# A change to a kernel

A Trainium2 kernel in raw Bass. Each change is traced through the code before it is run; then its result is given, and at the end why.

## The inputs

The reference program's inputs, by name, type and shape:

~~~text
x: float32 [8192, 128]
adj: float32 [8192, 8192]
L0_gnn_W: float32 [128, 128]
L0_gnn_B: float32 [128]
L0_ffn_gate_w: float32 [128, 16]
L0_ffn_gate_b: float32 [16]
L0_ffn_w1: float32 [16, 128, 256]
L0_ffn_b1: float32 [16, 256]
L0_ffn_w2: float32 [16, 256, 128]
L0_ffn_b2: float32 [16, 128]
L0_ffn_gamma: float32 [128]
L0_ffn_beta: float32 [128]
~~~

## The kernel

This version passes the check below. Parts that the changes do not touch are left out, as marked.

~~~python
import math
import concourse.bass as bass
from concourse import mybir
from contextlib import ExitStack
F32 = mybir.dt.float32
I32 = mybir.dt.int32
U32 = mybir.dt.uint32
ALU = mybir.AluOpType
ACT = mybir.ActivationFunctionType
AX = mybir.AxisListType
P = 128
EPS = 1e-5
TINY = 1e-18
PEAK = math.exp(-2.0)
def gnn_moe_kernel(nc, x, adj, gnn_w, gnn_b, gate_w, gate_b, w1, b1, w2, b2, gamma, beta, out):
    N, D = x.shape
    E, _, F = w1.shape
    FT = F // P
    K = 2
    TB = 4
    ROWS = TB * P
    GROUPS = N // ROWS
    JC = 512
    CHUNKS = N // JC
    RING = 8
    PAIRS = JC // (2 * P)
    PPG = CHUNKS * PAIRS
    STEPS = GROUPS * PPG
    WSLOTS = 3
    TSLOTS = 3
    X_PARTS = RING // 2
    BEHIND = 2
    PARTS_OF = GROUPS // X_PARTS
    SQUARE_LEAD, LOG_LEAD, MASK_LEAD = 2, 3, 4
    assert PAIRS == 2 and CHUNKS % RING == 0 and RING % 2 == 0
    BATCHES = (8, 6, 2)
    TILES = (2, 2, 1)
    UR = [t * P for t in TILES]
    UW = max(UR)
    FIRST = [sum(BATCHES[:b]) for b in range(len(BATCHES) + 1)]
    assert FIRST[-1] == GROUPS
    REGION = [n * ROWS + u for n, u in zip(BATCHES, UR)]
    BASE = [sum(E * r + u for r, u in zip(REGION[:b], UR)) for b in range(len(BATCHES) + 1)]
    UNITS = [K * n * ROWS // u + E for n, u in zip(BATCHES, UR)]
    UNIT0 = [sum(UNITS[:b]) for b in range(len(BATCHES) + 1)]
    NU = UNIT0[-1]
    MOST = max(UNITS)
    KB = K * TB
    W1, W2, B2, B1 = 0, F, F + FT * D, F + FT * D + D
    BLOB = B1 + FT
    adj_v = adj.rearrange("(g b p) j -> p g b j", b=TB, p=P)
    out_v = out.rearrange("(g b p) d -> p g b d", b=TB, p=P)
    x_v = x.rearrange("(t p) d -> p t d", p=P)
    rows_in = nc.dram_tensor("rows_in", [BASE[-1], D], F32).ap()
    rows_out = [nc.dram_tensor(f"rows_out{b}", [n * UR[b], D], F32).ap() for b, n in enumerate(UNITS)]
    y_kept = nc.dram_tensor("y_kept", [GROUPS, P, TB * D], F32).ap()
    ctx = ExitStack()
    with ctx:
        def sb(name, shape, dt=F32):
            return ctx.enter_context(nc.sbuf_tensor(name, shape, dt))
        def sem(name):
            return ctx.enter_context(nc.semaphore(name))
        chunk = sb("chunk", [P, RING, TB, JC])
        wT = sb("wT", [P, WSLOTS, 2 * ROWS])
        msg = sb("msg", [P, N // P, D])
        xs = sb("xs", [P, N // P, D])
        blobs = sb("blobs", [P, E, BLOB])
# ... lines 68 to 72 left out
        beta_bc = sb("beta_bc", [P, D])
        ident = sb("ident", [P, P])
        ones = sb("ones", [P, P])
        before = sb("before", [P, P])
        eps = sb("eps", [P, 1])
        zeros = sb("zeros", [P, UW // P * D])
        pool_carrier = sb("pool_carrier", [1, 3])
        iota_e = sb("iota_e", [P, E])
# ... lines 81 to 84 left out
        y = sb("y", [P, TB, D])
        yT = sb("yT", [P, ROWS])
        accT = yT
        stats = sb("stats", [P, TB, 6])
# ... lines 89 to 97 left out
        idxf = sb("idxf", [P, TB, K])
        dv = sb("dv", [P, TB])
        ed = sb("ed", [P, TB])
        share = sb("share", [P, N // P, K])
        hot = sb("hot", [P, K, TB, E])
        both = sb("both", [P, TB, E])
        rank = sb("rank", [P, TB, E])
        picked = sb("picked", [P, K, TB, E])
        rowf = sb("rowf", [P, K, TB])
        row_now = sb("row_now", [P, K, TB], I32)
        row_all = sb("row_all", [P, GROUPS, KB])
        row_back = sb("row_back", [P, GROUPS, KB], I32)
        nexts = sb("nexts", [P, E])
        ends = sb("ends", [1, len(BATCHES), E], I32)
        count = sb("count", [P, E])
        units_of = sb("units_of", [P, E])
        units_to = sb("units_to", [P, E])
        moves = sb("moves", [P, E])
        move = sb("move", [P, max(BATCHES) * KB])
        unit_e = sb("unit_e", [1, MOST])
        unit_s = sb("unit_s", [1, MOST])
        work = sb("work", [P, max(MOST * E, max(BATCHES) * KB * (E - 1))])
        e_tab = sb("e_tab", [1, NU], I32)
        r_tab = sb("r_tab", [1, NU], I32)
        SLOTS, RIN, RT, HT, RO, BACK, ZS, FIN = 4, 8, 3, 3, 4, 4, 3, 2
        ring = chunk[:, :, :, :].rearrange("p r b j -> p (r b j)")
        def carve(start, n, width):
            return [ring[:, start + i * width:start + (i + 1) * width] for i in range(n)]
        slots = carve(0, SLOTS, BLOB)
        RIN_AT = SLOTS * BLOB
        RT_AT = RIN_AT + RIN * UW
        HT_AT = RT_AT + RT * UW
        RO_AT = HT_AT + HT * FT * UW
        HALF = RING // 2 * TB * JC
        rin = carve(RIN_AT, RIN, UW)
        rT = carve(RT_AT, RT, UW)
        hT = carve(HT_AT, HT, FT * UW)
        ro = carve(RO_AT, RO, UW)
        assert RO_AT + RO * UW <= HALF
        back = [t.rearrange("p (k d) -> p k d", k=KB) for t in carve(HALF, BACK, KB * D)]
        zs = [t.rearrange("p (b d) -> p b d", b=TB) for t in carve(HALF + BACK * KB * D, ZS, ROWS)]
        fin = [t.rearrange("p (b d) -> p b d", b=TB) for t in carve(HALF + BACK * KB * D + ZS * ROWS, FIN, ROWS)]
        tp = [ctx.enter_context(nc.psum_tensor(f"tp{i}", [P, 2 * ROWS], F32)) for i in range(TSLOTS)]
        acc = ctx.enter_context(nc.psum_tensor("acc", [P, ROWS], F32))
        misc = ctx.enter_context(nc.psum_tensor("misc", [P, ROWS], F32))
        T_BANK, H_BANK, O_BANK = [tp[(STEPS - i) % TSLOTS] for i in (3, 2, 1)]
        t_bank = [T_BANK[:, i * ROWS:i * ROWS + UW] for i in range(2)]
        h_bank = [H_BANK[:, i * ROWS:i * ROWS + FT * UW] for i in range(2)]
        o_bank = [O_BANK[:, i * ROWS:i * ROWS + UW] for i in range(2)]
        loaded = [sem(f"chunk_loaded{i}") for i in range(RING)]
        gate_in = sem("gate_in")
        weights_in = sem("weights_in")
        x_in = sem("x_in")
        x_part = [sem(f"x_part{i}") for i in range(X_PARTS)]
        mean_full = sem("mean_full")
        centred = sem("centred")
        scaled = sem("scaled")
        masked = sem("masked")
        logged = sem("logged")
        inverted = sem("inverted")
        squared = sem("squared")
        turned = sem("turned")
        weighted = sem("weighted")
        added = sem("added")
        accT_out = sem("accT_out")
        blank = sem("blank")
        zeros_ok = sem("zeros_ok")
        const_ok = sem("const_ok")
        vec = sem("vector_step")
        mv_ready = sem("mv_ready")
        lnv_ready = sem("lnv_ready")
        guessed = sem("guessed")
        rs_ready = sem("rs_ready")
# ... lines 171 to 185 left out
        idx_ready = sem("idx_ready")
        rin_full = [sem(f"rin_full{i}") for i in range(RIN)]
        rin_turned = sem("rin_turned")
        rT_ready = sem("rT_ready")
        slot_full = sem("slot_full")
        hid_full = sem("hid_full")
        hT_ready = sem("hT_ready")
        o_full = sem("o_full")
        ro_ready = sem("ro_ready")
        ro_out = [sem(f"ro_out{i}") for i in range(RO)]
        back_in = [sem(f"back_in{i}") for i in range(BACK)]
        back_free = sem("back_free")
        z_in = [sem(f"z_in{i}") for i in range(ZS)]
        fin_ready = sem("fin_ready")
        stored = [sem(f"stored{i}") for i in range(FIN)]
        block = ctx.enter_context(nc.Block())
        AT_ONCE = 16
        GATE_DMAS, EXPERT_DMAS = 4, 4 + FT
        POOL_CONSTS = 7 + len(BATCHES)
        CONSTS = POOL_CONSTS + 1
        MISC = 4
        SETUP_MISC = 2
        def batch_at(i):
            return max(b for b in range(len(BATCHES)) if UNIT0[b] <= i)
        GATE_PACE = 1
        TABLE_AT, PADS_AT = 28, 47
        TAIL_TABLES = len(BATCHES) - 1
        COMBINE_WAIT, COMBINE_PACE, COMBINE_LONG = 8, 6, 10
        starts = []
        for b, n in enumerate(BATCHES):
            for _ in range(n):
                at = UNIT0[b + 1] + COMBINE_WAIT
                pace = COMBINE_PACE if starts and UR[batch_at(starts[-1])] > P else COMBINE_LONG
                starts.append(max(at, starts[-1] + pace) if starts else at)
        LAST = starts[-1] + COMBINE_LONG + 2
        def batch_of(u):
            return max(b for b in range(len(BATCHES)) if UNIT0[b] <= u)
        def row(t):
            return t.rearrange("(a d) -> a d", a=1).partition_broadcast(P)
        def rows(t, g):
            return t[:, g * TB:(g + 1) * TB, :] if len(t.shape) == 3 else t[:, g * TB:(g + 1) * TB]
        @block.sync
        def _(sp):
            def load(g, c):
                sp.dma_start(chunk[:, c % RING, :, :],
                             adj_v[:, g, :, c * JC:(c + 1) * JC]).then_inc(loaded[c % RING], 16)
# ... lines 232 to 239 left out
            expert_parts = ((blobs[:, :, W1:W1 + F], w1.rearrange("e h f -> h e f")),
                            (blobs[:, :, W2:W2 + D], w2[:, 0:P, :].rearrange("e f h -> f e h")),
                            (blobs[:, :, W2 + D:W2 + 2 * D], w2[:, P:2 * P, :].rearrange("e f h -> f e h")),
                            *[(blobs[:, :, B1 + t:B1 + t + 1], b1[:, t * P:(t + 1) * P].rearrange("e p -> p e").unsqueeze(2))
                              for t in range(FT)],
                            (blobs[:, :, B2:B2 + D],
                             b2.rearrange("(a e) d -> a e d", a=1).partition_broadcast(P).rearrange("p a e d -> p (a e) d")))
            def load_gate_weights():
                for dst, src in ((gws[:, :], gate_w), (gb_bc[:, :], row(gate_b)),
                                 (gamma_bc[:, :], row(gamma)), (beta_bc[:, :], row(beta))):
                    sp.dma_start(dst, src).then_inc(gate_in, 16)
            def load_expert_part(i):
                dst, src = expert_parts[i]
                with nc.allow_non_contiguous_dma(reason="the columns of the hidden bias, once"):
                    sp.dma_start(dst, src).then_inc(weights_in, 16)
            def store_y(g):
                sp.wait_ge(ln_ready, g + 1)
                sp.dma_start(y_kept[g, :, :], y[:, :, :].rearrange("p b d -> p (b d)")).then_inc(y_stored, 16)
            region_ends, unit_rows = {}, {}
            def pad(b, e):
                if e == 0:
                    sp.wait_ge(ends_ready, b + 1)
                    sp.wait_ge(zeros_ok, 2)
                    _, values = nc.values_load_multi_w_load_instructions(
                        ends[0:1, b, :], engines=[mybir.EngineType.SP], min_val=0, max_val=BASE[-1] - UW,
                        skip_runtime_bounds_check_because="a region's start plus the rows counted in it")
                    region_ends.update(zip(range(E), values))
                sp.dma_start(rows_in[bass.ds(region_ends[e], UR[b]), :].rearrange("(p t) d -> p (t d)", t=TILES[b]),
                             zeros[:, 0:UR[b]]).then_inc(padded, 16)
            for g in range(GROUPS):
                for c in range(CHUNKS):
                    if g == GROUPS - 1 and c + RING >= CHUNKS:
                        break
                    sp.wait_ge(turned, (g * CHUNKS + c + 1) * PAIRS)
                    n = c + RING
                    load(g + n // CHUNKS, n % CHUNKS)
                    if g == 0 and c == CHUNKS // 2:
                        load_gate_weights()
                    if g == 1 and c % 2 == 0 and c // 2 < EXPERT_DMAS:
# ... lines 279 to 285 left out
            def load_rows(u):
# ... lines 287 to 298 left out
                if u >= RIN:
                    sp.wait_ge(rin_turned, u - RIN + 1)
                sp.dma_start(rin[u % RIN][:, 0:UR[b]],
                             rows_in[bass.ds(unit_rows[u], UR[b]), :].rearrange("(p t) d -> p (t d)", t=TILES[b])
                             ).then_inc(rin_full[u % RIN], 16)
            def store_rows(u):
                b = batch_of(u)
                sp.wait_ge(ro_ready, u + 1)
                at = (u - UNIT0[b]) * UR[b]
                sp.dma_start(rows_out[b][at:at + UR[b], :].rearrange("(p t) d -> p (t d)", t=TILES[b]),
                             ro[u % RO][:, 0:UR[b]]).then_inc(ro_out[u % RO], 16)
            def load_z(g):
                if g == 0:
                    sp.wait_ge(y_stored, (GROUPS - 1) * 16)
                if g == GROUPS - 1:
                    sp.wait_ge(y_stored, GROUPS * 16)
                if g >= ZS:
                    sp.wait_ge(fin_ready, g - ZS + 1)
                sp.dma_start(zs[g % ZS].rearrange("p b d -> p (b d)"), y_kept[g, :, :]).then_inc(z_in[g % ZS], 16)
            def store_out(g):
                sp.wait_ge(fin_ready, g + 1)
                sp.dma_start(out_v[:, g, :, :], fin[g % FIN]).then_inc(stored[g % FIN], 16)
            sp.wait_ge(turned, (GROUPS - 1) * PPG + PPG - RING // 2 * PAIRS)
            for u in range(RIN):
                load_rows(u)
            sp.wait_ge(turned, STEPS)
            for i in range(LAST + 2):
                if 1 <= i <= NU:
                    store_rows(i - 1)
                if i + RIN < NU:
                    load_rows(i + RIN)
                if i == 9 * GATE_PACE:
                    store_y(GROUPS - 1)
                if 0 <= i - PADS_AT < E:
                    pad(len(BATCHES) - 1, i - PADS_AT)
                for g in range(GROUPS):
                    if i == starts[g] - COMBINE_PACE:
                        load_z(g)
                    if i == starts[g] + COMBINE_LONG + 1:
                        store_out(g)
            for i in range(FIN):
                sp.wait_ge(stored[i], GROUPS // FIN * 16)
        @block.gpsimd
        def _(pool):
            pool.memset(ident[:, :], 0.0).then_inc(blank, 1)
            pool.memset(before[:, :], 1.0).then_inc(blank, 1)
            pool.memset(ones[:, :], 1.0).then_inc(const_ok, 1)
            pool.memset(eps[:, :], EPS).then_inc(const_ok, 1)
            pool.wait_ge(blank, 2)
            pool.affine_select(out=ident[:, :], in_=ident[:, :], compare_op=ALU.not_equal, fill=1.0,
                               base=0, pattern=[[-1, P]], channel_multiplier=1).then_inc(const_ok, 1)
            pool.affine_select(out=before[:, :], in_=before[:, :], compare_op=ALU.is_gt, fill=0.0,
# ... lines 351 to 366 left out
            def carry():
                pool.tensor_tensor(pool_carrier[0:1, 0:1], pool_carrier[0:1, 1:2], pool_carrier[0:1, 2:3],
                                   ALU.mult).then_inc(carried, 1)
            for g in range(GROUPS):
# ... lines 371 to 374 left out
                for k in range(K):
                    for b in range(TB):
                        pool.indirect_dma_start(
                            rows_in, bass.IndirectOffsetOnAxis(row_now[:, k, b:b + 1].bitcast(U32), 0),
                            y[:, b, :], None).then_inc(scattered, 16)
            def results_there(b):
                for i in range(RO):
                    pool.wait_ge(ro_out[i], UNIT0[b + 1] // RO * 16)
            for b, n in enumerate(BATCHES):
                for g in range(FIRST[b], FIRST[b + 1]):
                    pool.wait_ge(carried, GROUPS + g)
                    if g == FIRST[b]:
                        results_there(b)
                        pool.wait_ge(idx_ready, b + 1)
                    if g >= BACK:
                        pool.wait_ge(back_free, g - BACK + 1)
                    carry()
                    for kb in range(KB):
                        pool.indirect_dma_start(
                            back[g % BACK][:, kb, :], None, rows_out[b],
                            bass.IndirectOffsetOnAxis(row_back[:, g, kb:kb + 1].bitcast(U32), 0)).then_inc(back_in[g % BACK], 16)
        @block.scalar
        def _(act):
            act.preload_act_table_set("natural_log_exp_and_others")
            act.sem_inc(weighted, WSLOTS)
            act.wait_ge(const_ok, CONSTS)
            def slot(c):
                return chunk[:, c % RING, :, :]
            def log(g, c):
                act.wait_ge(masked, g * CHUNKS + c + 1)
                act.activation(slot(c), slot(c), ACT.Ln, bias=TINY).then_inc(logged, 1)
            def invert(g, c):
                act.wait_ge(logged, g * CHUNKS + c + 1)
                act.activation(slot(c), slot(c), ACT.Exp, scale=-1.0).then_inc(inverted, 1)
            def weigh(g, m):
                act.wait_ge(turned, g * PPG + m + 1)
                act.wait_ge(added, g * PPG + m + 1)
                act.activation(wT[:, (g * PPG + m) % WSLOTS, :], tp[(g * PPG + m) % TSLOTS][:, :], ACT.Exp, scale=-2.0).then_inc(weighted, 1)
            def guess(j, i):
                act.wait_ge(mv_ready, j + 1)
                act.activation(lnv[:, i, :], mv_now[:, i, :, 1], ACT.Ln, bias=eps[:, 0:1]).then_inc(lnv_ready, 1)
                act.wait_ge(lnv_ready, j + 1)
                act.activation(rs[:, i, :], lnv[:, i, :], ACT.Exp, scale=-0.5).then_inc(guessed, 1)
            def gate_slot(g, m):
                if m == 4:
                    guess(GROUPS + g, 0)
                if m == 16:
                    act.wait_ge(diff_ready, g + 1)
                    act.activation(ed[:, :], dv[:, :], ACT.Exp).then_inc(exp_ready, 1)
            def keep_turned(j):
                act.wait_ge(misc_full, j * SETUP_MISC + 1)
                act.activation(yT[:, :], misc[:, :], ACT.Copy).then_inc(misc_read, 1)
            log(0, 0)
            guess(0, 0)
# ... lines 429 to 431 left out
            log(0, 1)
            invert(0, 1)
            keep_turned(1)
            log(0, 2)
            guess(2, 0)
            invert(0, 2)
            for g in range(GROUPS):
                for m in range(PPG):
                    c, k = divmod(m, PAIRS)
                    weigh(g, m)
                    if g == 0 and k == 1 and c + 2 < GROUPS:
                        keep_turned(c + 2)
                    n = c + LOG_LEAD
                    if not (g == GROUPS - 1 and n >= CHUNKS):
                        (log if k == 0 else invert)(g + n // CHUNKS, n % CHUNKS)
                    if g:
                        gate_slot(g - 1, m - BEHIND)
                    elif k == 0 and c + 3 < GROUPS:
                        guess(c + 3, (c + 3) % 2)
            def copy_rows(u):
                act.wait_ge(rin_turned, u + 1)
                if u >= RT:
                    act.wait_ge(hid_full, u - RT + 1)
                n = UR[batch_of(u)]
                act.activation(rT[u % RT][:, 0:n], t_bank[u % 2][:, 0:n], ACT.Copy).then_inc(rT_ready, 1)
            def relu_hidden(u):
                act.wait_ge(hid_full, u + 1)
                if u >= HT:
                    act.wait_ge(o_full, u - HT + 1)
                n = UR[batch_of(u)]
                for t in range(FT):
                    ins = act.activation(hT[u % HT][:, t * n:(t + 1) * n], h_bank[u % 2][:, t * n:(t + 1) * n],
                                         ACT.Relu, bias=slots[u % SLOTS][:, B1 + t:B1 + t + 1])
                ins.then_inc(hT_ready, 1)
            def combine_slot(g, m):
                i = g % 2
                if m == 4:
                    guess(2 * GROUPS + g, i)
                if m == 7:
                    act.wait_ge(rs_ready, g + 1)
                    for b in range(TB):
                        ins = act.activation(zs[g % ZS][:, b, :], zs[g % ZS][:, b, :], ACT.Identity,
                                             bias=shift[:, i, b:b + 1], scale=rs[:, i, b:b + 1])
                    ins.then_inc(zn_ready, 1)
            copy_rows(0)
            copy_rows(1)
            relu_hidden(0)
            for i in range(LAST):
                if i + 2 < NU:
                    copy_rows(i + 2)
                if i + 1 < NU:
                    relu_hidden(i + 1)
                if i % GATE_PACE == 0:
                    gate_slot(GROUPS - 1, i // GATE_PACE)
                for g in range(GROUPS):
                    combine_slot(g, i - starts[g])
        @block.vector
        def _(dve):
            steps = [0]
            def done(ins):
                steps[0] += 1
                ins.then_inc(vec, 1)
            def need():
                dve.wait_ge(vec, steps[0])
            def link(ins):
                done(ins)
                need()
            def slot(c):
                return chunk[:, c % RING, :, :]
            def mask(g, c):
                dve.wait_ge(loaded[c % RING], (g * (CHUNKS // RING) + c // RING + 1) * 16)
                dve.scalar_tensor_tensor(out=slot(c), in0=slot(c), scalar=1.0, in1=slot(c),
                                         op0=ALU.is_lt, op1=ALU.mult).then_inc(masked, 1)
            def square(g, c):
                dve.wait_ge(inverted, g * CHUNKS + c + 1)
                dve.scalar_tensor_tensor(out=slot(c), in0=slot(c), scalar=2.0, in1=slot(c),
                                         op0=ALU.subtract, op1=ALU.mult).then_inc(squared, 1)
            def row_stats(src):
                for b in range(TB):
                    ins = dve.bn_stats(stats[:, b, :], src[:, b, :])
                done(ins)
            def row_moments(i):
                need()
                for b in range(TB):
                    ins = dve.bn_aggr(mv_now[:, i, b, :], stats[:, b, :])
                ins.then_inc(mv_ready, 1)
            def refine(j, i, to):
                dve.wait_ge(guessed, j + 1)
                need()
                link(dve.scalar_tensor_tensor(out=nt[:, :], in0=mv_now[:, i, :, 1], scalar=EPS, in1=rs[:, i, :],
                                              op0=ALU.add, op1=ALU.mult))
                link(dve.tensor_tensor(nt[:, :], nt[:, :], rs[:, i, :], ALU.mult))
                link(dve.tensor_scalar(nt[:, :], nt[:, :], -0.5, 1.5, ALU.mult, ALU.add))
                done(dve.tensor_tensor(to, rs[:, i, :], nt[:, :], ALU.mult))
            dve.sem_inc(misc_read, 1)
            dve.wait_ge(x_in, 2 * 16)
            dve.tensor_scalar(wgs[:, :], wgs[:, :], PEAK, None, ALU.mult).then_inc(scaled, 1)
            dve.tensor_scalar(bg_bc[:, :], bg_bc[:, :], PEAK, None, ALU.mult).then_inc(scaled, 1)
            dve.memset(stats[:, :, :], 0.0).then_inc(const_ok, 1)
            dve.wait_ge(const_ok, CONSTS)
# ... lines 532 to 535 left out
            def norm_stats(j):
                dve.wait_ge(x_part[j // PARTS_OF], 16)
                if j:
                    dve.wait_ge(mv_ready, j)
                row_stats(rows(xs, j))
                row_moments(j % 2)
            def norm_rows(j):
                refine(j, j % 2, rows(rstd, j))
            def keep_messages(j):
                dve.wait_ge(misc_full, j * SETUP_MISC + 2)
                need()
                for b in range(TB):
                    ins = dve.scalar_tensor_tensor(out=rows(msg, j)[:, b, :], in0=misc[:, b * D:(b + 1) * D],
                                                   scalar=rows(rstd, j)[:, b:b + 1], in1=bg_bc[:, :],
                                                   op0=ALU.mult, op1=ALU.add)
                ins.then_inc(misc_read, 1)
            def message_slot(m):
                c, k = divmod(m, PAIRS)
                if k == 0 and c + 3 < GROUPS:
                    norm_stats(c + 3)
                if k == 1 and c + 2 < GROUPS:
                    norm_rows(c + 2)
                    keep_messages(c + 2)
# ... lines 559 to 571 left out
            def gate_sum(g):
                dve.wait_ge(added, (g + 1) * PPG + WSLOTS)
                dve.tensor_copy(accT[:, :], acc[:, :]).then_inc(accT_out, 1)
            def gate_slot(g, m):
                results = SETUP_MISC * GROUPS + g * MISC
# ... lines 577 to 643 left out
                if m == 23:
                    dve.wait_ge(exp_ready, g + 1)
                    done(dve.tensor_scalar(dv[:, :], ed[:, :], 1.0, None, ALU.add))
                if m == 24:
                    need()
# ... lines 649 to 655 left out
            def table_slot(b, m):
                n, most = BATCHES[b], BATCHES[b] * ROWS // UR[b]
                first = region0[:, b, :]
                if m == 0:
# ... lines 660 to 700 left out
                if m == 9:
                    need()
                    dve.tensor_scalar(e_tab[:, now], u_e, float(E - 1), None, ALU.min).then_inc(table_ready, 1)
                    done(dve.tensor_tensor(u_s, unit_no[:, 0:UNITS[b]], u_s, ALU.subtract))
                if m == 10:
# ... lines 706 to 710 left out
                if m == 12:
                    need()
                    dve.tensor_scalar(r_tab[:, now], u_s, float(BASE[b + 1] - UR[b]), None, ALU.min).then_inc(table_ready, 1)
                    done(dve.tensor_scalar(moves[:, :], units_of[:, :], float(UR[b]), -float(REGION[b]), ALU.mult, ALU.add))
                wide = [P, n * KB, E - 1]
# ... lines 716 to 732 left out
            for g in range(GROUPS):
# ... lines 734 to 738 left out
                for m in range(PPG):
                    if g and m == BEHIND:
                        gate_sum(g - 1)
                    c, k = divmod(m, PAIRS)
                    n = c + (MASK_LEAD if k == 0 else SQUARE_LEAD)
                    if not (g == GROUPS - 1 and n >= CHUNKS):
                        (mask if k == 0 else square)(g + n // CHUNKS, n % CHUNKS)
                    if g == 0:
                        message_slot(m)
                    else:
                        gate_slot(g - 1, m - BEHIND)
                    for b in range(TAIL_TABLES):
                        if g == FIRST[b + 1] + 1:
                            table_slot(b, m)
            experts = {}
            def fetch(u):
                b = batch_of(u)
                if u == 0:
                    dve.wait_ge(weights_in, EXPERT_DMAS * 16)
                if u == UNIT0[b]:
                    dve.wait_ge(table_ready, 2 * b + 2)
                if u == UNIT0[b] or u % AT_ONCE == 0:
                    upper = min(u // AT_ONCE * AT_ONCE + AT_ONCE, UNIT0[b + 1])
                    _, values = nc.values_load_multi_w_load_instructions(
                        e_tab[0:1, u:upper], engines=[mybir.EngineType.DVE], min_val=0, max_val=E - 1,
                        skip_runtime_bounds_check_because="a count of experts, clamped to the last one")
                    experts.update(zip(range(u, upper), values))
                if u >= SLOTS:
                    dve.wait_ge(ro_ready, u - SLOTS + 1)
                dve.tensor_copy(slots[u % SLOTS], blobs[:, bass.ds(experts[u], 1), :].rearrange("p a f -> p (a f)")).then_inc(slot_full, 1)
            def add_bias(u):
                dve.wait_ge(o_full, u + 1)
                if u >= RO:
                    dve.wait_ge(ro_out[u % RO], u // RO * 16)
                n, t = UR[batch_of(u)], TILES[batch_of(u)]
                dve.tensor_tensor(ro[u % RO][:, 0:n].rearrange("p (t d) -> p t d", t=t),
                                  o_bank[u % 2][:, 0:n].rearrange("p (t d) -> p t d", t=t),
                                  slots[u % SLOTS][:, B2:B2 + D].unsqueeze(1).to_broadcast([P, t, D]),
                                  ALU.add).then_inc(ro_ready, 1)
            def combine_slot(g, m):
                i, z = g % 2, zs[g % ZS]
                if m == 0:
                    dve.wait_ge(z_in[g % ZS], (g // ZS + 1) * 16)
                    dve.wait_ge(back_in[g % BACK], (g // BACK + 1) * KB * 16)
                if m in (0, 1):
                    if m == 1:
                        need()
                    for b in range(TB):
                        ins = dve.scalar_tensor_tensor(out=z[:, b, :], in0=back[g % BACK][:, m * TB + b, :],
                                                       scalar=rows(share, g)[:, b, m:m + 1], in1=z[:, b, :],
                                                       op0=ALU.mult, op1=ALU.add)
                    done(ins)
                if m == 2:
                    need()
                    dve.sem_inc(back_free, 1)
                    row_stats(z)
                if m == 3:
                    row_moments(i)
                if m == 5:
                    refine(2 * GROUPS + g, i, rs[:, i, :])
                if m == 6:
                    need()
                    dve.scalar_tensor_tensor(out=shift[:, i, :], in0=mv_now[:, i, :, 0], scalar=-1.0, in1=rs[:, i, :],
                                             op0=ALU.mult, op1=ALU.mult).then_inc(rs_ready, 1)
                if m == 8:
                    dve.wait_ge(zn_ready, g + 1)
                    done(dve.tensor_tensor(z, z, gamma_bc[:, :].unsqueeze(1).to_broadcast([P, TB, D]), ALU.mult))
                if m == 9:
                    need()
                    if g >= FIN:
                        dve.wait_ge(stored[g % FIN], g // FIN * 16)
                    dve.tensor_tensor(fin[g % FIN], z, rows(xs, g), ALU.add).then_inc(fin_ready, 1)
            dve.wait_ge(turned, (GROUPS - 1) * PPG + PPG - RING // 2 * PAIRS)
            for u in range(2):
                fetch(u)
            gate_sum(GROUPS - 1)
            for i in range(LAST):
                if 1 <= i <= NU:
                    add_bias(i - 1)
                if i + 2 < NU:
                    fetch(i + 2)
                if i % GATE_PACE == 0:
                    gate_slot(GROUPS - 1, i // GATE_PACE)
                table_slot(len(BATCHES) - 1, i - TABLE_AT)
                for g in range(GROUPS):
                    combine_slot(g, i - starts[g])
        @block.tensor
        def _(pe):
            pe.sem_inc(added, WSLOTS)
            pe.wait_ge(const_ok, CONSTS)
            pe.wait_ge(scaled, 1)
            pe.matmul(misc[:, 0:D], ones[:, :], wgs[:, :], start=True, stop=True).then_inc(mean_full, 1)
            def turn_rows(src):
                for b in range(TB):
                    ins = pe.transpose(misc[:, b * P:(b + 1) * P], src[:, b, :], ident[:, :])
                ins.then_inc(misc_full, 1)
            def message_turn(j):
                pe.wait_ge(misc_read, 1 + j * SETUP_MISC)
                pe.wait_ge(x_part[j // PARTS_OF], 16)
                turn_rows(rows(xs, j))
            def message_products(j):
                pe.wait_ge(misc_read, 1 + j * SETUP_MISC + 1)
                for b in range(TB):
                    ins = pe.matmul(misc[:, b * D:(b + 1) * D], yT[:, b * P:(b + 1) * P], wgs[:, :],
                                    start=True, stop=True)
                ins.then_inc(misc_full, 1)
# ... lines 845 to 848 left out
            def gate_slot(g, m):
                results = 1 + SETUP_MISC * GROUPS + g * MISC
                if m == 1:
                    pe.wait_ge(accT_out, g + 1)
                    pe.wait_ge(misc_read, results)
                    for b in range(TB):
                        ins = pe.transpose(misc[:, b * P:(b + 1) * P], accT[:, b * P:(b + 1) * P], ident[:, :])
                    ins.then_inc(misc_full, 1)
                if m == 7:
                    pe.wait_ge(ln_ready, g + 1)
                    turn_rows(y)
                if m == 10:
                    pe.wait_ge(misc_read, results + 2)
                    for b in range(TB):
                        ins = pe.matmul(misc[:, b * E:(b + 1) * E], yT[:, b * P:(b + 1) * P], gws[:, :],
                                        start=True, stop=True)
                    ins.then_inc(misc_full, 1)
                if m == 17:
                    pe.wait_ge(hot_ready, g + 1)
                    flat = both[:, :, :].rearrange("p b e -> p (b e)")
                    pe.matmul(misc[:, 0:TB * E], before[:, :], flat, start=True, stop=False, skip_group_check=True)
                    for d in range(1, TB):
                        pe.matmul(misc[:, d * E:TB * E], ones[:, :], flat[:, 0:(TB - d) * E], start=False,
                                  stop=(d == TB - 1), skip_group_check=True)
                    for b in range(TB):
                        ins = pe.matmul(misc[:, TB * E:(TB + 1) * E], ones[:, :], flat[:, b * E:(b + 1) * E],
                                        start=(b == 0), stop=(b == TB - 1), skip_group_check=True)
                    ins.then_inc(misc_full, 1)
            def products(g, m):
                pe.wait_ge(weighted, WSLOTS + g * PPG + m + 1)
                if g and m == 0:
                    pe.wait_ge(accT_out, g)
                if g == 0 and m % PAIRS == 0:
                    pe.wait_ge(misc_read, 1 + (m // PAIRS + 1) * SETUP_MISC)
                for k in range(2):
                    n = 2 * m + k
                    ins = pe.matmul(acc[:, :], msg[:, n, :], wT[:, (g * PPG + m) % WSLOTS, k * ROWS:(k + 1) * ROWS],
                                    start=(n == 0), stop=(n == 2 * PPG - 1))
                ins.then_inc(added, 1)
            for g in range(GROUPS):
                if g == 1:
                    pe.wait_ge(gate_in, GATE_DMAS * 16)
                for m in range(PPG):
                    c, k = divmod(m, PAIRS)
                    s = g * PPG + m
                    if k == 0:
                        pe.wait_ge(squared, g * CHUNKS + c + 1)
                    if s >= TSLOTS:
                        pe.wait_ge(weighted, WSLOTS + s + 1 - TSLOTS)
                    for t in range(2):
                        for b in range(TB):
                            j = (2 * k + t) * P
                            ins = pe.transpose(tp[s % TSLOTS][:, t * ROWS + b * P:t * ROWS + (b + 1) * P],
                                               chunk[:, c % RING, b, j:j + P], ident[:, :])
                    ins.then_inc(turned, 1)
                    if s >= BEHIND:
                        products(*divmod(s - BEHIND, PPG))
                    if g == 0 and c + 2 < GROUPS:
                        (message_turn if k == 0 else message_products)(c + 2)
                    if g:
                        gate_slot(g - 1, m - BEHIND)
            for m in range(PPG - BEHIND, PPG):
                products(GROUPS - 1, m)
            def turn_tile(u):
                pe.wait_ge(rin_full[u % RIN], (u // RIN + 1) * 16)
                if u >= 2:
                    pe.wait_ge(rT_ready, u - 1)
                for t in range(TILES[batch_of(u)]):
                    ins = pe.transpose(t_bank[u % 2][:, t * P:(t + 1) * P], rin[u % RIN][:, t * D:(t + 1) * D], ident[:, :])
                ins.then_inc(rin_turned, 1)
            def hidden(u):
                pe.wait_ge(slot_full, u + 1)
                pe.wait_ge(rT_ready, u + 1)
                if u >= 2:
                    pe.wait_ge(hT_ready, u - 1)
                n = UR[batch_of(u)]
                for t in range(FT):
                    ins = pe.matmul(h_bank[u % 2][:, t * n:(t + 1) * n],
                                    slots[u % SLOTS][:, W1 + t * P:W1 + (t + 1) * P], rT[u % RT][:, 0:n],
                                    start=True, stop=True)
                ins.then_inc(hid_full, 1)
            def output(u):
                pe.wait_ge(hT_ready, u + 1)
                if u >= 2:
                    pe.wait_ge(ro_ready, u - 1)
                n = UR[batch_of(u)]
                for r in range(0, n, P):
                    for t in range(FT):
                        ins = pe.matmul(o_bank[u % 2][:, r:r + D], hT[u % HT][:, t * n + r:t * n + r + P],
                                        slots[u % SLOTS][:, W2 + t * D:W2 + (t + 1) * D],
                                        start=(t == 0), stop=(t == FT - 1))
                ins.then_inc(o_full, 1)
            turn_tile(0)
            turn_tile(1)
            hidden(0)
            for i in range(NU):
                if i + 2 < NU:
                    turn_tile(i + 2)
                if i + 1 < NU:
                    hidden(i + 1)
                output(i)
                if i % GATE_PACE == 0:
                    gate_slot(GROUPS - 1, i // GATE_PACE)
_INS = ['x', 'adj', 'L0_gnn_W', 'L0_gnn_B', 'L0_ffn_gate_w', 'L0_ffn_gate_b', 'L0_ffn_w1', 'L0_ffn_b1',
        'L0_ffn_w2', 'L0_ffn_b2', 'L0_ffn_gamma', 'L0_ffn_beta']
_OUTS = [((8192, 128), 'float32')]
def kernel(**inputs):
    import numpy as _np
    import concourse.bacc as _bacc
    from concourse import mybir as _mybir
    from concourse.bass_utils import run_bass_kernel_spmd as _run
    nc = _bacc.Bacc("TRN2", target_bir_lowering=False, num_devices=1)
    arrays, args = {}, []
    for name in _INS:
        a = _np.ascontiguousarray(inputs[name])
        arrays[f"in_{name}_dram"] = a
        args.append(nc.dram_tensor(f"in_{name}_dram", a.shape, _mybir.dt.from_np(a.dtype), kind="ExternalInput").ap())
    for i, (shape, dtype) in enumerate(_OUTS):
        dt = _mybir.dt.from_np(_np.dtype(dtype))
        args.append(nc.dram_tensor(f"out_{i}_dram", shape, dt, kind="ExternalOutput").ap())
    gnn_moe_kernel(nc, *args)
    r = _run(nc, [arrays], core_ids=[0])
    got = tuple(r.results[0][f"out_{i}_dram"] for i in range(len(_OUTS)))
    return got[0]
~~~

## The check

Each version is built for the chip and then run in the instruction-level simulator with its race detector on. The run must end, and the outputs must be finite and agree with the reference within bounds. A version can fail by a data race, a semaphore race, a deadlock, NaN or inf, wrong values, a read of memory that it has not written, or a refusal by the build. The simulator fills memory that was never written with NaN and refuses most reads of bytes that still belong to an earlier tile. The race detector takes semaphore waits and drains, with what follows from them, as order. Queue order serves between TensorE's matmuls and transposes, except in the row-tile case below; on another engine it does not order a compute instruction's write after an earlier compute instruction's read, whatever the distance. It also counts as data races, when nothing orders them, two engines on one PSUM bank and 32-partition quadrant, reads included; two matmuls from different row tiles of one tiling mode into one bank and quadrant; and two Pool instructions in which different Q7 cores both read or both write the same 16 partitions, the cores being counted from each operand's start partition. A wait on an engine's compute instruction covers its earlier compute instructions. Most reads of SBUF or PSUM bytes last written under another tensor's name are refused, padding included.

## Change 1, to the kernel above

~~~diff
--- before.py
+++ after.py
@@ -119,31 +119,32 @@
         work = sb("work", [P, max(MOST * E, max(BATCHES) * KB * (E - 1))])
         e_tab = sb("e_tab", [1, NU], I32)
         r_tab = sb("r_tab", [1, NU], I32)
-        SLOTS, RIN, RT, HT, RO, BACK, ZS, FIN = 4, 8, 3, 3, 4, 4, 3, 2
+        SLOTS, RIN, RT, HT, RO, BACK, ZS, FIN = 6, 8, 4, 4, 4, 4, 3, 2
+        T_BANKS, H_BANKS, O_BANKS = 4, 3, 4
+        TURN_LEAD, HIDDEN_LEAD, FETCH_LEAD = 4, 2, 4
         ring = chunk[:, :, :, :].rearrange("p r b j -> p (r b j)")
-        def carve(start, n, width):
-            return [ring[:, start + i * width:start + (i + 1) * width] for i in range(n)]
+        spent = msg[:, :, :].rearrange("p n d -> p (n d)")
+        def carve(start, n, width, of=None):
+            of = ring if of is None else of
+            return [of[:, start + i * width:start + (i + 1) * width] for i in range(n)]
         slots = carve(0, SLOTS, BLOB)
         RIN_AT = SLOTS * BLOB
-        RT_AT = RIN_AT + RIN * UW
-        HT_AT = RT_AT + RT * UW
-        RO_AT = HT_AT + HT * FT * UW
+        RO_AT = RIN_AT + RIN * UW
         HALF = RING // 2 * TB * JC
         rin = carve(RIN_AT, RIN, UW)
-        rT = carve(RT_AT, RT, UW)
-        hT = carve(HT_AT, HT, FT * UW)
+        rT = carve(0, RT, UW, spent)
+        hT = carve(RT * UW, HT, FT * UW, spent)
         ro = carve(RO_AT, RO, UW)
-        assert RO_AT + RO * UW <= HALF
+        assert RO_AT + RO * UW <= HALF and (RT + HT * FT) * UW <= N // P * D
         back = [t.rearrange("p (k d) -> p k d", k=KB) for t in carve(HALF, BACK, KB * D)]
         zs = [t.rearrange("p (b d) -> p b d", b=TB) for t in carve(HALF + BACK * KB * D, ZS, ROWS)]
         fin = [t.rearrange("p (b d) -> p b d", b=TB) for t in carve(HALF + BACK * KB * D + ZS * ROWS, FIN, ROWS)]
         tp = [ctx.enter_context(nc.psum_tensor(f"tp{i}", [P, 2 * ROWS], F32)) for i in range(TSLOTS)]
         acc = ctx.enter_context(nc.psum_tensor("acc", [P, ROWS], F32))
         misc = ctx.enter_context(nc.psum_tensor("misc", [P, ROWS], F32))
-        T_BANK, H_BANK, O_BANK = [tp[(STEPS - i) % TSLOTS] for i in (3, 2, 1)]
-        t_bank = [T_BANK[:, i * ROWS:i * ROWS + UW] for i in range(2)]
-        h_bank = [H_BANK[:, i * ROWS:i * ROWS + FT * UW] for i in range(2)]
-        o_bank = [O_BANK[:, i * ROWS:i * ROWS + UW] for i in range(2)]
+        t_bank = [tp[0][:, i * UW:(i + 1) * UW] for i in range(T_BANKS)]
+        h_bank = [tp[1][:, 0:FT * UW], tp[1][:, ROWS:ROWS + FT * UW], tp[2][:, 0:FT * UW]]
+        o_bank = [half[:, i * UW:(i + 1) * UW] for half in (tp[2][:, ROWS:2 * ROWS], acc[:, :]) for i in range(2)]
         loaded = [sem(f"chunk_loaded{i}") for i in range(RING)]
         gate_in = sem("gate_in")
         weights_in = sem("weights_in")
@@ -453,14 +454,14 @@
                 if u >= RT:
                     act.wait_ge(hid_full, u - RT + 1)
                 n = UR[batch_of(u)]
-                act.activation(rT[u % RT][:, 0:n], t_bank[u % 2][:, 0:n], ACT.Copy).then_inc(rT_ready, 1)
+                act.activation(rT[u % RT][:, 0:n], t_bank[u % T_BANKS][:, 0:n], ACT.Copy).then_inc(rT_ready, 1)
             def relu_hidden(u):
                 act.wait_ge(hid_full, u + 1)
                 if u >= HT:
                     act.wait_ge(o_full, u - HT + 1)
                 n = UR[batch_of(u)]
                 for t in range(FT):
-                    ins = act.activation(hT[u % HT][:, t * n:(t + 1) * n], h_bank[u % 2][:, t * n:(t + 1) * n],
+                    ins = act.activation(hT[u % HT][:, t * n:(t + 1) * n], h_bank[u % H_BANKS][:, t * n:(t + 1) * n],
                                          ACT.Relu, bias=slots[u % SLOTS][:, B1 + t:B1 + t + 1])
                 ins.then_inc(hT_ready, 1)
             def combine_slot(g, m):
@@ -473,14 +474,15 @@
                         ins = act.activation(zs[g % ZS][:, b, :], zs[g % ZS][:, b, :], ACT.Identity,
                                              bias=shift[:, i, b:b + 1], scale=rs[:, i, b:b + 1])
                     ins.then_inc(zn_ready, 1)
-            copy_rows(0)
-            copy_rows(1)
-            relu_hidden(0)
+            for u in range(TURN_LEAD):
+                copy_rows(u)
+            for u in range(HIDDEN_LEAD):
+                relu_hidden(u)
             for i in range(LAST):
-                if i + 2 < NU:
-                    copy_rows(i + 2)
-                if i + 1 < NU:
-                    relu_hidden(i + 1)
+                if i + TURN_LEAD < NU:
+                    copy_rows(i + TURN_LEAD)
+                if i + HIDDEN_LEAD < NU:
+                    relu_hidden(i + HIDDEN_LEAD)
                 if i % GATE_PACE == 0:
                     gate_slot(GROUPS - 1, i // GATE_PACE)
                 for g in range(GROUPS):
@@ -772,7 +774,7 @@
                     dve.wait_ge(ro_out[u % RO], u // RO * 16)
                 n, t = UR[batch_of(u)], TILES[batch_of(u)]
                 dve.tensor_tensor(ro[u % RO][:, 0:n].rearrange("p (t d) -> p t d", t=t),
-                                  o_bank[u % 2][:, 0:n].rearrange("p (t d) -> p t d", t=t),
+                                  o_bank[u % O_BANKS][:, 0:n].rearrange("p (t d) -> p t d", t=t),
                                   slots[u % SLOTS][:, B2:B2 + D].unsqueeze(1).to_broadcast([P, t, D]),
                                   ALU.add).then_inc(ro_ready, 1)
             def combine_slot(g, m):
@@ -809,14 +811,14 @@
                         dve.wait_ge(stored[g % FIN], g // FIN * 16)
                     dve.tensor_tensor(fin[g % FIN], z, rows(xs, g), ALU.add).then_inc(fin_ready, 1)
             dve.wait_ge(turned, (GROUPS - 1) * PPG + PPG - RING // 2 * PAIRS)
-            for u in range(2):
+            for u in range(FETCH_LEAD):
                 fetch(u)
             gate_sum(GROUPS - 1)
             for i in range(LAST):
                 if 1 <= i <= NU:
                     add_bias(i - 1)
-                if i + 2 < NU:
-                    fetch(i + 2)
+                if i + FETCH_LEAD < NU:
+                    fetch(i + FETCH_LEAD)
                 if i % GATE_PACE == 0:
                     gate_slot(GROUPS - 1, i // GATE_PACE)
                 table_slot(len(BATCHES) - 1, i - TABLE_AT)
@@ -911,41 +913,44 @@
                 products(GROUPS - 1, m)
             def turn_tile(u):
                 pe.wait_ge(rin_full[u % RIN], (u // RIN + 1) * 16)
-                if u >= 2:
-                    pe.wait_ge(rT_ready, u - 1)
+                if u >= T_BANKS:
+                    pe.wait_ge(rT_ready, u - T_BANKS + 1)
                 for t in range(TILES[batch_of(u)]):
-                    ins = pe.transpose(t_bank[u % 2][:, t * P:(t + 1) * P], rin[u % RIN][:, t * D:(t + 1) * D], ident[:, :])
+                    ins = pe.transpose(t_bank[u % T_BANKS][:, t * P:(t + 1) * P], rin[u % RIN][:, t * D:(t + 1) * D], ident[:, :])
                 ins.then_inc(rin_turned, 1)
             def hidden(u):
                 pe.wait_ge(slot_full, u + 1)
                 pe.wait_ge(rT_ready, u + 1)
-                if u >= 2:
-                    pe.wait_ge(hT_ready, u - 1)
+                if u >= H_BANKS:
+                    pe.wait_ge(hT_ready, u - H_BANKS + 1)
                 n = UR[batch_of(u)]
                 for t in range(FT):
-                    ins = pe.matmul(h_bank[u % 2][:, t * n:(t + 1) * n],
+                    ins = pe.matmul(h_bank[u % H_BANKS][:, t * n:(t + 1) * n],
                                     slots[u % SLOTS][:, W1 + t * P:W1 + (t + 1) * P], rT[u % RT][:, 0:n],
                                     start=True, stop=True)
                 ins.then_inc(hid_full, 1)
             def output(u):
                 pe.wait_ge(hT_ready, u + 1)
-                if u >= 2:
-                    pe.wait_ge(ro_ready, u - 1)
+                if u >= O_BANKS:
+                    pe.wait_ge(ro_ready, u - O_BANKS + 1)
+                elif u == O_BANKS // 2:
+                    pe.wait_ge(accT_out, GROUPS)
                 n = UR[batch_of(u)]
                 for r in range(0, n, P):
                     for t in range(FT):
-                        ins = pe.matmul(o_bank[u % 2][:, r:r + D], hT[u % HT][:, t * n + r:t * n + r + P],
+                        ins = pe.matmul(o_bank[u % O_BANKS][:, r:r + D], hT[u % HT][:, t * n + r:t * n + r + P],
                                         slots[u % SLOTS][:, W2 + t * D:W2 + (t + 1) * D],
                                         start=(t == 0), stop=(t == FT - 1))
                 ins.then_inc(o_full, 1)
-            turn_tile(0)
-            turn_tile(1)
-            hidden(0)
+            for u in range(TURN_LEAD):
+                turn_tile(u)
+            for u in range(HIDDEN_LEAD):
+                hidden(u)
             for i in range(NU):
-                if i + 2 < NU:
-                    turn_tile(i + 2)
-                if i + 1 < NU:
-                    hidden(i + 1)
+                if i + TURN_LEAD < NU:
+                    turn_tile(i + TURN_LEAD)
+                if i + HIDDEN_LEAD < NU:
+                    hidden(i + HIDDEN_LEAD)
                 output(i)
                 if i % GATE_PACE == 0:
                     gate_slot(GROUPS - 1, i // GATE_PACE)
~~~

### Trace

**Step 1. Hunks in order.**
- Buffers: `SLOTS` 4→6, `RT` and `HT` 3→4. New counts are `T_BANKS, H_BANKS, O_BANKS = 4, 3, 4` and leads 4, 2, 4. `rT` and `hT` move from `chunk` into `msg` (`spent`), and `RO_AT` shifts.
- PSUM: `t_bank` becomes four slices of `tp[0]`. `h_bank` becomes both halves of `tp[1]` plus the first half of `tp[2]`. `o_bank` becomes two slices of `tp[2]`'s second half plus two of `acc`.
- ACT: `copy_rows` and `relu_hidden` use the new moduli, and the prologue and leads are longer.
- DVE: `add_bias` uses `O_BANKS`, and `fetch` runs four ahead.
- PE: `turn_tile`, `hidden` and `output` have waits at the new depths. `output` gains a wait on `accT_out`, and the prologue is longer.

**Step 2. Sizes.** `w2[:, P:2 * P, :]` as the last part gives F = 256 and FT = 2, so UW = 256 and BLOB = 256 + 256 + 128 + 2 = 642. The slots take 3852 words, `rin` 2048, and `ro` 1024, ending at 6924. HALF is 4·4·512 = 8192. In `msg`, (4 + 8)·256 = 3072 ≤ 64·128 = 8192. Both assertions hold and no new allocation is made.

**Step 3. Does `rT` overwrite messages still being read?** The first writer of `spent` is `copy_rows(0)`, after `act.wait_ge(rin_turned, u + 1)`. That increment comes from a PE transpose issued after the last `products(GROUPS - 1, m)`, and a wait on an engine's compute instruction covers its earlier compute instructions. Every read of `msg` is therefore done. Each `rT[u % RT]` is written by ACT before `hidden(u)` reads it, with `rT_ready` ≥ u+1, and `hT` is written before `output` reads it. The name is `msg` throughout. This closes.

**Step 4. Are the old contents of `tp` and `acc` finished with?** The last `products` waits for `weighted` ≥ 3 + 512, so every `weigh` read of `tp` has completed before `turn_tile(0)`. `acc` is read by `gate_sum(15)` on DVE. `output(2)` is the first to write `acc`, and takes `pe.wait_ge(accT_out, GROUPS)` because `u == O_BANKS // 2` = 2. `output(3)` follows it on PE. The handover is ordered.

**Step 5. `slots` at depth six.** At trip i, DVE runs `add_bias(i-1)`, then `fetch(i+4)`, which waits for `ro_ready` ≥ i-1. `add_bias(i-2)` supplies that. For i = 2, `fetch(6)` waits for `ro_ready` ≥ 1. `add_bias(0)` is the last reader of slot 0 and follows `output(0)`, which follows `relu_hidden(0)`. The reuse is ordered.

**Step 6. Can the longer leads deadlock?** At trip i, PE runs `turn_tile(i+4)`, waiting for `rT_ready` ≥ i+1; `hidden(i+2)`, waiting for `hT_ready` ≥ i and `rT_ready` ≥ i+3; and `output(i)`, waiting for `hT_ready` ≥ i+1.
ACT runs `copy_rows(i+4)`, waiting for `hid_full` ≥ i+1, then `relu_hidden(i+2)`, waiting for `o_full` ≥ i-1.
- Trip 0: `rT_ready` reaches 4 in ACT's prologue and `hid_full` reaches 2 in PE's.
- Trip 10: `copy_rows(14)` needs `hidden(10)`, which PE issued at trip 8; `output(10)` needs `relu_hidden(10)`, which ACT issued at trip 8.
- Last trips: the `< NU` guards skip work alike on both engines.

The printed waits form no cycle. Parts of `gate_slot`, `load_rows` and `table_slot` are left out, and nothing is assumed of them.

**Step 7. PSUM banks of `h_bank`.** A bank is 2 KiB, or 512 fp32. `h_bank[0]` and `h_bank[1]` are `tp[1]` words 0–511 and 512–1023, and `h_bank[2]` is `tp[2]` words 0–511. Each has its own bank. `hidden(3)` reuses the first after `hT_ready` ≥ 1. No conflict arises here.

**Step 8. PSUM banks of `t_bank`: do neighbouring slots share one?** `t_bank = [tp[0][:, i * UW:(i + 1) * UW] for i in range(T_BANKS)]` gives words 0–255, 256–511, 512–767 and 768–1023. Slots 0 and 1 therefore lie in the first bank of `tp[0]`, slots 2 and 3 in the second. Previously each slot began at `i * ROWS`, in a bank of its own.

The prologue on PE is `turn_tile(0)`, then `turn_tile(1)`. The latter waits only for `rin_full[1]` ≥ 16, since `if u >= T_BANKS` is false for u = 1. It writes words 256–511 of bank 0 over all 128 partitions. On ACT, `copy_rows(0)` waits for `rin_turned` ≥ 1, set by `turn_tile(0)` alone, and reads words 0–255 of the same bank and quadrants.

Could anything order these two? `turn_tile(1)` has no wait on `rT_ready`, and `copy_rows(0)` has no wait for `rin_turned` ≥ 2. `rin_full[1]` comes from a DMA that waits on nothing ACT does in the tail. So a PE write and an ACT read of one bank are unordered. The Trainium skill's PSUM page says disjoint columns do not help: any two different engines on one bank and quadrant raise a collision. This is a data race on every schedule.

**Step 9. Does it recur in the steady state?** `turn_tile(5)` at trip 1 waits for `rT_ready` ≥ 2, so `copy_rows(1)` has finished. `copy_rows(4)`, however, reads slot 0 once `rin_turned` ≥ 5, while `turn_tile(5)` writes slot 1. Nothing separates that pair either.

**Step 10. `o_bank`.** Slots 0 and 1 share the second bank of `tp[2]`; slots 2 and 3 share `acc`. `add_bias(0)` on DVE reads slot 0 after `o_full` ≥ 1. `output(1)` writes slot 1 after `hT_ready` ≥ 2, with no wait on `ro_ready` because 1 < 4, and none on `accT_out` because 1 ≠ 2. This is a second unordered pair, PE against DVE, met later.

**Step 11. Weighing.** The storage moves, slot reuse, the `acc` handover and the waits between engines close on printed lines. The packing of two 256-word slots into one bank does not: the waits protect each slot's words but not the bank. The first meeting expected is `turn_tile(1)` against `copy_rows(0)` in `tp[0]`, with the `o_bank` pair after it. Values would probably be right in a plain simulation, so the race detector is where this version should fail, with a PSUM bank conflict.

Verdict before the run: it fails with a data race (chance of passing: 4 in 100).

### Result

The version failed with a data race.

~~~text
PsumBankConflict: PSUM bank conflict (core 0): Activation READ(tp0) and the earlier PE WRITE(tp0) both use PSUM bank 0, partitions 0-31, and nothing orders them: the earlier instruction is PE instruction #5553 and engine Activation is only synchronized with PE instructions through #5551.
Prior Instruction I-18742 :  PE Matmult out=[dt.float32@tp0_set+384:[[1024, 128], [1, 128]]] in=[dt.float32@ident_set:[[128, 128], [1, 128]], dt.float32@chunk_set+4236:[[16384, 128], [1, 128]]] start_tensor_calc=True stop_tensor_calc=True is_transpose=True tile_size=(128, 128) tile_position=(0, 0)  update:S[rin_turned]++1
Current Instruction I-5878 : ACT Activation wait:S[rin_turned]>=1 out=[dt.float32@msg_set:[[8192, 128], [1, 256]]] in=[dt.float32@tp0_set:[[1024, 128], [1, 256]], 0, 1, 0] func=ActivationFunctionType.Copy  update:S[rT_ready]++1
~~~

## Trying a fix

Step 8 found it: `tp0_set+384` is `turn_tile(1)`, PE #5553; ACT's `rin_turned` ≥ 1 covers only #5551. Step 10's `o_bank` pairs are alike. Each slot needs its own bank; with `h_bank` at three, seven banks leave two each for `t_bank` and `o_bank`.

~~~diff
--- before.py
+++ after.py
@@ -121,5 +121,5 @@
         r_tab = sb("r_tab", [1, NU], I32)
         SLOTS, RIN, RT, HT, RO, BACK, ZS, FIN = 6, 8, 4, 4, 4, 4, 3, 2
-        T_BANKS, H_BANKS, O_BANKS = 4, 3, 4
+        T_BANKS, H_BANKS, O_BANKS = 2, 3, 2
         TURN_LEAD, HIDDEN_LEAD, FETCH_LEAD = 4, 2, 4
         ring = chunk[:, :, :, :].rearrange("p r b j -> p (r b j)")
@@ -143,7 +143,7 @@
         acc = ctx.enter_context(nc.psum_tensor("acc", [P, ROWS], F32))
         misc = ctx.enter_context(nc.psum_tensor("misc", [P, ROWS], F32))
-        t_bank = [tp[0][:, i * UW:(i + 1) * UW] for i in range(T_BANKS)]
+        t_bank = [tp[0][:, i * ROWS:i * ROWS + UW] for i in range(T_BANKS)]
         h_bank = [tp[1][:, 0:FT * UW], tp[1][:, ROWS:ROWS + FT * UW], tp[2][:, 0:FT * UW]]
-        o_bank = [half[:, i * UW:(i + 1) * UW] for half in (tp[2][:, ROWS:2 * ROWS], acc[:, :]) for i in range(2)]
+        o_bank = [tp[2][:, ROWS:ROWS + UW], acc[:, 0:UW]]
         loaded = [sem(f"chunk_loaded{i}") for i in range(RING)]
         gate_in = sem("gate_in")
~~~

Each slot now has its bank, and the waits become `rT_ready` ≥ u-1 and `ro_ready` ≥ u-1. `output(1)`, first to write `acc`, takes the `accT_out` wait since `O_BANKS // 2` is 1. The leads stay: `turn_tile(i + 4)` needs `copy_rows(i + 2)`, issued two trips earlier, and `turn_tile(2)` needs only `copy_rows(0)`. No cycle shows on printed lines. The left-out parts of `gate_slot` and `load_rows` leave some risk under the longer leads. Chance of passing: 88 in 100.

The patched version passed the check.

The run confirms that the two-bank layout passes with the leads of 4, 2 and 4 kept; it was not run on a chip, and no hunk was tested alone. The patch cures the fault and gives up depth: `T_BANKS` and `O_BANKS` fall to 2. "Each slot needs its own bank" is too strong, as waits between neighbours could serve. "`turn_tile(2)` needs only `copy_rows(0)`" omits its `rin_full[2]` wait.

## Why change 1 failed

The rule comes from the check and the Trainium skill's PSUM page: two engines on one bank and 32-partition quadrant must be ordered, even at different columns. Before the change, the `i * ROWS` spacing gave each slot its own bank, so the slot waits guarded the bank too.

A chip would be harmed when the two overlap: the page measured TensorE writes against ScalarE reads at disjoint columns raising `PSUM_COLLISION`, mostly with wrong data read (not run for this kernel).

The trace in hindsight. The forecast of failure was right, and step 8 decided it. Step 2's "so UW = 256" gives a wrong reason for a right number: `UW` is `max(UR)`, 2 · P from `TILES`, and does not come from F.

Step 8's claim that the load "waits on nothing ACT does in the tail" leaned on partly left-out `load_rows`; the message settles the point that matters by reporting that nothing orders the pair. Step 8's "any two different engines on one bank and quadrant raise a collision" leaves out that the accesses must meet in time. Step 11's "Values would probably be right" is a guess, not run.

Step 10's `o_bank` pair (`output(1)` against `add_bias(0)`) was never reached in the failing run. By the code it is real: for `output(1)`, 1 < 4 rules out the wait on `ro_ready`, and 1 ≠ 2 the one on `accT_out`. The patched version lacks it: its two output slots are in `tp[2]` and `acc`, reused after `ro_ready`.

To carry over. When a change packs more PSUM slots into the same tensors, divide each slot's offset by the 512-fp32 bank, and check that semaphore waits order the accesses of different engines to one bank and 32-partition quadrant, such as a write of one slot by TensorE and a read of its bank neighbour by another engine.
